# A change to a kernel

A Trainium2 kernel in raw Bass. Each change is traced through the code before it is run; then its result is given, and at the end why.

## The inputs

From the reference program:

~~~python
kernel_name = 'mk_seq_postln_d2_jaxref_r8_d3d2a6'
~~~

The reference program's inputs, by name, type and shape:

~~~text
L0_attn_x: float32 [2, 512, 512]
L0_attn_w_qkv: float32 [512, 768]
L0_attn_w_o: float32 [512, 512]
L0_ffn_bases: int8 [4, 512, 512]
L0_ffn_alphas: float32 [4, 512, 1]
L1_attn_in_proj_w: float32 [18560, 512]
L1_attn_conv_w: float32 [10240, 1, 4]
L1_attn_conv_b: float32 [10240]
L1_attn_dt_bias: float32 [128]
L1_attn_A_log: float32 [128]
L1_attn_D: float32 [128]
L1_attn_norm_w: float32 [8192]
L1_attn_out_w: float32 [512, 8192]
L1_ffn_base_W: float32 [512, 512]
L1_ffn_gate_W: float32 [28, 512]
L1_ffn_lora_A: float32 [28, 8, 512]
L1_ffn_lora_B: float32 [28, 512, 8]
~~~

## The kernel

This version passes the check below. Parts that the changes do not touch are left out, as marked.

~~~python
from contextlib import ExitStack
import numpy as np
import concourse.bass as bass
from concourse import mybir
F32 = mybir.dt.float32
F32R = mybir.dt.float32r
BF16 = mybir.dt.bfloat16
I8 = mybir.dt.int8
U32 = mybir.dt.uint32
ALU = mybir.AluOpType
ACT = mybir.ActivationFunctionType
AX_X = mybir.AxisListType.X
P = 128
SEQS, SEQ, DIM = 2, 512, 512
CHUNKS = SEQS * SEQ // P
CPS = SEQ // P
KT = DIM // P
EPS = 1e-5
HEADS, KV_HEADS, HD = 32, 8, 16
REP = HEADS // KV_HEADS
GROUP_COLS = (REP + 2) * HD
# ... lines 22 to 24 left out
SSM_HEADS, HEAD_P, STATE, GROUPS, TAPS = 128, 64, 128, 8, 4
INNER = SSM_HEADS * HEAD_P
UNIT_HEADS = SSM_HEADS // GROUPS // 2
UNIT = UNIT_HEADS * HEAD_P
UT = UNIT // P
# ... lines 30 to 35 left out
SIDE = EXPERTS + LORA
class Named:
# ... lines 38 to 41 left out
    def ps(self, name, shape, dt=F32):
        return self.ctx.enter_context(self.nc.psum_tensor(name, shape, dt))
    def sem(self, name):
        return self.ctx.enter_context(self.nc.semaphore(name))
def wait(eng, sem, value):
    if not (isinstance(value, int) and value <= 0):
        eng.wait_ge(sem, value)
# ... lines 49 to 52 left out
def over(ap, n):
    p, a = ap.shape
    return ap.unsqueeze(2).to_broadcast([p, a, n])
# ... lines 56 to 60 left out
def attention(nc, d, keep):
    with ExitStack() as ctx:
        n = Named(nc, ctx)
        attn, ident, wq_t = keep["attn"], keep["ident"], keep["wq_t"]
        ITS = SEQS * KV_HEADS
# ... lines 66 to 70 left out
        VCOLS = P // REP
        xT = n.sb("xT0", [P, KT, SEQS * SEQ])
        wqkv = n.sb("wqkv", [P, KT, KV_HEADS * GROUP_COLS])
        qkv = n.sb("qkv", [P, ITS, CPS, GROUP_COLS])
# ... lines 75 to 89 left out
        vs = n.sb("v_ones", [P, 2, CPS, VCOLS])
        mx = n.sb("max_cols", [P, CPS, PAIRS, 64], F32R)
        qT = n.sb("qT", [P, 2, PAIRS, SEQ], F32R)
        kT = n.sb("kT", [P, 2, 2, SEQ], F32R)
# ... lines 94 to 96 left out
        top = n.sb("row_max", [P, CPS, REP])
        inv = n.sb("inv_sum", [P, CPS * REP])
# ... lines 99 to 106 stand in the diff
        consts, weight = n.sem("consts"), n.sem("weight_steps")
        proj_done, proj_out = n.sem("proj_done"), n.sem("proj_out")
# ... lines 109 to 113 left out
        o_out, o_flipped = n.sem("o_out"), n.sem("o_flipped")
# ... lines 115 to 146 left out
        def more(it):
            return not (isinstance(it, int) and it == ITS - 1)
        K_UNITS = [[(0, 0)], [(1, 0), (3, 3 * P)], [(2, 0)]]
        BLOCK_AT = {0: 0, 1: 512, 3: 512 + 3 * P, 2: 1024}
        with nc.Block() as block:
            @block.sync
            def _(sp):
# ... lines 154 to 184 stand in the diff
                        src = qs[:, par, c, 2 * j:2 * j + 2].rearrange("p h n -> p (h n)")
                        last = pe.transpose(pF[0:ROWS, b, c * P:(c + 1) * P], src.bitcast(F32), ident[:])
                    last.then_inc(f_done, 1)
                def flip_k(b, par):
                    for c in range(CPS):
                        src = ks[:, par, c].rearrange("p u n -> p (u n)")
                        last = pe.transpose(pF[0:ROWS, b, c * P:(c + 1) * P], src.bitcast(F32), ident[:])
                    last.then_inc(f_done, 1)
                def flip_max(b):
                    for c in range(CPS):
                        src = mx[:, c].rearrange("p j n -> p (j n)")[:, 0:68]
                        last = pe.transpose(pF[0:68, b, c * P:(c + 1) * P], src.bitcast(F32), ident[:])
                    last.then_inc(f_done, 1)
                def for_maxima(b, par, u):
                    qc, heads = UNITS[u]
                    wide = (qc + 1) * P
                    for i, r in enumerate(heads):
                        last = pe.matmul(pF[:, b, i * wide:(i + 1) * wide], qT[0:ROWS, par, r // 2, qc * P:(qc + 1) * P],
                                         kT[0:ROWS, par, r % 2, 0:wide], start=True, stop=True)
                    last.then_inc(f_done, 1)
                def key_scores(it, par, r):
                    for u, unit in enumerate(K_UNITS):
                        wait(pe, exp_done, it * HEADS_K + r * 3 + u - 2)
                        for j, at in unit:
                            wide = (CPS - j) * P
                            pe.matmul(pK[:, u, at:at + wide], kT[0:STACK, par, r % 2, j * P:(j + 1) * P],
                                      qT[0:STACK, par, r // 2, j * P:], start=True, stop=False)
                            last = pe.matmul(pK[:, u, at:at + P], mask_b[:], ident_b[:], start=False, stop=True)
                        last.then_inc(k_done, 1)
                def values(it, par):
# ... lines 215 to 217 left out
                    for j in range(CPS):
                        at = BLOCK_AT[j]
                        for r in range(REP):
                            last = pe.matmul(pO[r * VCOLS:(r + 1) * VCOLS, j * P:], vs[:, par, j],
                                             probsT[:, r, at:at + (CPS - j) * P], start=j == 0, stop=j == CPS - 1)
                    last.then_inc(pv_done, 1)
                def flip_o(it):
                    pe.wait_ge(o_out, it + 1)
                    for c in range(CPS):
                        last = pe.transpose(pO[:, c * P:(c + 1) * P], oT[:, c * P:(c + 1) * P], ident[:])
# ... lines 228 to 233 left out
                def claim_first(what):
                    p = BODY.index(what) - 4
                    if p > 0:
# ... lines 237 to 246 stand in the diff
                        pe.wait_ge(*claimed(it, what))
                        return bank(what)
                    def maxima(lo, hi):
                        for u in range(lo, hi):
# ... lines 251 to 255 left out
                    if not (isinstance(it, int) and it == 0):
# ... lines 257 to 272 left out
                    values(it, par)
                bodies(pe, body)
# ... lines 275 to 288 stand in the diff
                    for v in range(2):
                        m = act.activation(kT[0:ROWS, 1 - par, v], pF[0:ROWS, bank(("k", 0))], ACT.Copy,
                                           scale=select[0:ROWS, v:v + 1])
                    m.then_inc(f_act, 1)
# ... lines 293 to 300 stand in the diff
                        m = act.activation(qT[MAX_AT:STACK, par, j], pF[64 * j:64 * j + 4, bank(("mx", 0))], ACT.Copy)
                    m.then_inc(f_act, 1)
                    if not (isinstance(it, int) and it == 0):
# ... lines 304 to 307 left out
                    for r in range(REP):
                        for u in range(3):
                            act.wait_ge(k_done, it * HEADS_K + r * 3 + u + 1)
                            wide = 2 * P if u == 2 else 4 * P
                            act.activation(probsT[:, r, u * 512:u * 512 + wide], pK[:, u, 0:wide], ACT.Exp,
# ... lines 313 to 316 left out
            def _(dve):
                dve.wait_ge(in_q, 32)
                done = 0
                for k in range(KT):
                    for q in range(QUANT):
# ... lines 322 to 324 left out
                        dve.tensor_tensor(dst, alphas[:, q], bases[:, k, q], ALU.mult).then_inc(weight, 1)
                        done += 1
                        if q:
                            dve.wait_ge(weight, done)
                            dve.tensor_tensor(wq_t[:, k], wq_t[:, k], wtmp[:], ALU.add).then_inc(weight, 1)
                            done += 1
                for k in range(KT):
                    dve.wait_ge(wo_high, k + 1)
                    dve.tensor_tensor(wo_parts[1][:, k], wo[:, k], wo_parts[0][:, k].bitcast(F32), ALU.subtract).then_inc(wo_low, 1)
                def read_fill(it, what, par):
# ... lines 335 to 339 left out
                    if kind == "max":
                        qc, heads = UNITS[i]
                        wide = (qc + 1) * P
                        for n_, r in enumerate(heads):
                            m = dve.tensor_tensor_reduce(pF[:, b, n_ * wide:(n_ + 1) * wide],
                                                         pF[:, b, n_ * wide:(n_ + 1) * wide],
                                                         row_mask[:, CPS * P - wide:], 1.0, MASKED, ALU.add, ALU.max,
                                                         top[:, qc, r:r + 1])
                        m.then_inc(f_dve, 1)
                    else:
                        dve.tensor_copy(qT[0:ROWS, par, i], pF[0:ROWS, b]).then_inc(f_dve, 1)
                def columns(it):
                    dve.wait_ge(*out_of(it, AHEAD[-1]))
                    at = mx[:, :, :, 0:4].rearrange("p c j (h two) -> p (c j) h two", two=2)
                    src = top[:].rearrange("p c (j h) -> p (c j) h", h=2)
                    high, low = at[:, :, :, 0], at[:, :, :, 1]
                    dve.tensor_scalar(high, src, -1.0, None, ALU.mult).then_inc(max_high, 1)
                    dve.wait_ge(max_high, it + 2)
# ... lines 358 to 364 stand in the diff
                        dst = attn[:, :, it, :]
                    else:
                        dst = attn[:, :, bass.ds(it, 1), :].rearrange("p c a n -> p c (a n)")
                    dve.tensor_tensor(dst.rearrange("p c (r e) -> p c r e", r=REP),
                                      o[:, :, 0:HD].rearrange("p (c r) e -> p c r e", r=REP),
                                      inv[:].rearrange("p (c r) -> p c r", r=REP).unsqueeze(3).to_broadcast([P, CPS, REP, HD]),
                                      ALU.mult).then_inc(norm_done, 1)
# ... lines 372 to 375 left out
                def body(it, par):
# ... lines 377 to 379 left out
                    if not (isinstance(it, int) and it == 0):
# ... lines 381 to 388 left out
            def _(pool):
# ... lines 390 to 412 left out
                pool.tensor_copy(kT[MAX_AT:P], select_max[MAX_AT:P].unsqueeze(1).unsqueeze(3)
                                 .to_broadcast([P - MAX_AT, 2, 2, SEQ])).then_inc(consts, 1)
                pool.wait_ge(consts, 17)
                pool.tensor_copy(ident_b[:], ident[:]).then_inc(consts, 1)
                def rotate(it, par):
                    if isinstance(it, int):
                        src = qkv[:, it]
                    else:
                        src = qkv[:, bass.ds(it, 1)].rearrange("p a c n -> p (a c) n")
                    heads = src[:, :, 0:(REP + 1) * HD].rearrange("p c (h i two) -> p c h i two", h=REP + 1, two=2)
                    even, odd = heads[:, :, :, :, 0], heads[:, :, :, :, 1]
                    shape = [P, CPS, REP + 1, HD // 2]
# ... lines 425 to 432 stand in the diff
                    pool.wait_ge(rope, base + 4)
                    for at, (a, b, op) in enumerate(((0, 1, ALU.subtract), (2, 3, ALU.add))):
# ... lines 435 to 439 left out
                    if not (isinstance(it, int) and it < 2):
# ... lines 441 to 446 left out
                    pool.tensor_tensor(q_high, q_in.unsqueeze(2).to_broadcast([P, CPS * REP, 2, HD]),
                                       one[:].unsqueeze(1).to_broadcast([P, CPS * REP, 2, HD]), ALU.mult).then_inc(rope, 1)
                    for u in range(2):
                        pool.tensor_tensor(k_parts[:, :, 3 * u:3 * u + 3:2], k_twice,
                                           one[:].unsqueeze(1).to_broadcast([P, CPS, 2, HD]), ALU.mult).then_inc(rope, 1)
                    pool.wait_ge(rope, base + 11)
                    pool.tensor_tensor(q_low, q_in, q_high[:, :, 0].bitcast(F32), ALU.subtract).then_inc(rope, 1)
                    pool.tensor_tensor(k_parts[:, :, 1:6:3], k_twice, k_parts[:, :, 0:6:3].bitcast(F32),
                                       ALU.subtract).then_inc(rope, 1)
# ... lines 456 to 461 stand in the diff
    def __init__(self):
        self.first = [("x", j, 0) for j in range(UT)] + [("bc", 0, 0), ("bc", 0, 1), ("bc", 1, 0)]
# ... lines 464 to 485 left out
    def emptied(self, g, k, i, sems):
        flat = [(kk, x) for kk, ev in enumerate(self.steps) for x in ev]
        p = sum(len(e) for e in self.steps[:k]) + i - 2
        if p < 0 and isinstance(g, int) and g == 0:
# ... lines 490 to 512 left out
class Front:
    def __init__(self, nc, n):
# ... lines 515 to 533 left out
        self.bc_w_high, self.bc_w_split = n.sem("bc_w_high"), n.sem("bc_w_split")
# ... lines 535 to 546 left out
    def group_tables(self, sp, tables, last, skips, g, ahead):
# ... lines 548 to 551 left out
        sp.dma_start(self.tab[:, 2], last[:, :, heads].to_broadcast([P, CHUNKS, 2 * UNIT_HEADS])).then_inc(self.in_tables, 16)
        sp.dma_start(self.skip[:], indexed(skips, g, ahead).to_broadcast([P, 2 * UNIT_HEADS])).then_inc(self.in_tables, 16)
    def cums(self, sp, cum_rows, g, k, ahead=0):
# ... lines 555 to 557 left out
    def project(self, pe, event, bank, unit, group):
        kind, j, b = event
        w = self.wx if kind == "x" else self.wbc
        if b == 0 and kind == "x":
            pe.wait_ge(self.x_w_split, unit * UT + j + 1)
        elif b == 0:
            pe.wait_ge(self.bc_w_split, group * 2 + j + 1)
        cols = slice(b * SEQ, (b + 1) * SEQ)
        split_product(pe, self.p_mix[:, bank], [lambda k, i=i: w[:, i, j, k] for i in range(2)],
                      [lambda k, x=x: x[:, k, cols] for x in (self.x_high, self.x_low)], KT).then_inc(self.mix_done, 1)
# ... lines 568 to 594 left out
    def bc_high_part(self, dve, loads, j):
        dve.wait_ge(self.in_raw[j], loads * 16)
        dve.tensor_copy(self.wbc[:, 0, j], self.raw[:, j]).then_inc(self.bc_w_high, 1)
# ... lines 598 to 601 left out
    def bc_low_part(self, pool, g, j):
        pool.wait_ge(self.bc_w_high, g * 2 + j + 1)
        pool.tensor_tensor(self.wbc[:, 1, j], self.raw[:, j], self.wbc[:, 0, j].bitcast(F32),
                           ALU.subtract).then_inc(self.bc_w_split, 1)
class Ahead:
    def __init__(self, nc, n, front):
        self.front = front
        width = DIM + SIDE
# ... lines 610 to 627 left out
        self.norm3 = n.sem("norm3")
# ... lines 629 to 633 left out
    def load_lora(self, sp, w):
        for i, (lo, hi) in enumerate(self.HALVES):
            sp.dma_start(self.lora[0:hi - lo, i], w[lo:hi, :]).then_inc(self.in_b4, 16)
    def high_part(self, act, k):
        act.wait_ge(self.in_w4[k], 16)
        act.activation(self.high[k], self.raw[k], ACT.Copy).then_inc(self.w4_high, 1)
# ... lines 640 to 644 left out
    def moments(self, dve, i, src):
        dve.bn_stats(self.stats[:, i % 2], src).then_inc(self.stats_done, 1)
# ... lines 647 to 649 left out
        dve.tensor_scalar(self.mv[:, i, 1:2], self.mv[:, i, 1:2], EPS, None, ALU.add).then_inc(self.var_done, 1)
# ... lines 651 to 653 left out
    def norm(self, dve, i, dst, sem):
        dve.wait_ge(self.rstd_done, i + 1)
        dve.tensor_scalar(dst, dst, self.mv[:, i, 0:1], self.rstd[:, i:i + 1], ALU.subtract, ALU.mult).then_inc(sem, 1)
def layer0_tail(nc, d, keep):
    with ExitStack() as ctx:
        n = Named(nc, ctx)
        attn, ident, wq_t, acc = keep["attn"], keep["ident"], keep["wq_t"], keep["acc"]
        front = keep["front"]
# ... lines 662 to 675 left out
            w_parts = [keep["wo_parts"], [n1.sb(f"w_lin_{part}", [P, KT, DIM], F32R) for part in ("high", "low")]]
# ... lines 677 to 700 left out
        with nc.Block() as block:
# ... lines 702 to 728 left out
            def _(pe):
# ... lines 730 to 769 left out
                for i in range(2 * CHUNKS):
                    c = i % CHUNKS
                    wait(pe, th_out, i - 1)
                    src = (dt if i < CHUNKS else cum)[:, c * P:(c + 1) * P]
                    pe.transpose(pT[:, i % 2, 0:P], src, ident[:]).then_inc(th_done, 1)
                channels(BEFORE_TABLES, len(PLAN.first))
            @block.scalar
            def _(act):
                for i in range(3 * CHUNKS):
                    if 2 <= i < 2 + KT:
                        act.activation(w_parts[1][0][:, i - 2], wq_t[:, i - 2], ACT.Copy).then_inc(w_lin_high, 1)
                    if i == CHUNKS:
                        act.wait_ge(in_dt, 16)
                        act.activation(dt_high[:], w_dt[:], ACT.Copy).then_inc(w_dt_high, 1)
                    act.wait_ge(flipped, i + 1)
                    src = pT[:, i % 2].rearrange("p (k t) -> p k t", k=KT)
# ... lines 786 to 791 left out
                    act.activation(dst, src, ACT.Copy).then_inc(high2, 1)
# ... lines 793 to 815 left out
                for i in range(2 * CHUNKS):
                    act.wait_ge(th_done, i + 1)
                    act.activation((dtT if i < CHUNKS else cumT)[:, i % CHUNKS], pT[:, i % 2, 0:P],
                                   ACT.Copy).then_inc(th_out, 1)
# ... lines 820 to 822 left out
            def _(dve):
                dve.memset(neg_half[:], -0.5).then_inc(const2, 1)
                dve.memset(ones[:], 1.0).then_inc(const2, 1)
                def residual(i):
# ... lines 827 to 830 left out
                    dve.tensor_tensor(dst[:, c], pM[:, i % 2], res[:, c], ALU.add).then_inc(sum_done, 1)
# ... lines 832 to 836 left out
                    dve.tensor_scalar(ve[:, i:i + 1], mv[:, i, 1:2], EPS, None, ALU.add).then_inc(var_done, 1)
                def norm(i):
# ... lines 839 to 841 left out
                    dve.tensor_scalar(dst[:, c], dst[:, c], mv[:, i, 0:1], rstd[:, i:i + 1],
                                      ALU.subtract, ALU.mult).then_inc(norm_done, 1)
# ... lines 844 to 879 left out
                dve.scalar_tensor_tensor(dt[:], dt[:], 0.0, dabs[:], ALU.max, ALU.add).then_inc(scan, 1)
                dve.wait_ge(scan, 1)
                dve.tensor_scalar(dabs[:], dt[:], head_small[:, 2:3], -1.0, ALU.mult, ALU.mult).then_inc(stats_done, 1)
                dve.wait_ge(stats_done, 4 * CHUNKS + 1)
                dve.wait_ge(const2, 2)
                for c in range(CHUNKS):
                    cols = slice(c * P, (c + 1) * P)
                    dve.tensor_tensor_scan(cum[:, cols], ones[:], dabs[:, cols], 0.0, ALU.mult, ALU.add).then_inc(scan, 1)
# ... lines 888 to 904 left out
class Experts:
# ... lines 906 to 908 left out
        front = keep["front"]
# ... lines 910 to 929 left out
        self.xT = (front.x_low[:].rearrange("p k t -> p (k t)")[:, 0:4 * KT * P]
                   .rearrange("p (a i k t) -> p a i k t", a=2, i=2, k=KT))
        self.norm3, self.const4 = self.ahead.norm3, n.sem("const4")
# ... lines 933 to 961 left out
        for i, (lo, hi) in enumerate(self.ahead.HALVES):
# ... lines 963 to 965 left out
        for i, (lo, hi) in enumerate(self.ahead.HALVES):
# ... lines 967 to 980 left out
    def empty(self, act, c):
        act.wait_ge(self.flipped, c + 1)
        wait(act, self.base_read, c - 1)
        act.activation(self.xT[:, c % 2, 0], self.pT[:, c % 2].rearrange("p (k t) -> p k t", k=KT), ACT.Copy).then_inc(self.high4, 1)
    def empty_side(self, act, c):
        act.wait_ge(self.side_done, c + 1)
        wait(act, self.h_done, c - 1)
        act.activation(self.side[:, c % 2], self.pS[:, c % 2, 0:SIDE], ACT.Copy).then_inc(self.side_out, 1)
# ... lines 989 to 994 left out
        for i, (lo, hi) in enumerate(self.ahead.HALVES):
# ... lines 996 to 1007 left out
    def low(self, dve, c):
        dve.wait_ge(self.high4, c + 1)
        dve.tensor_tensor(self.xT[:, c % 2, 1], self.pT[:, c % 2].rearrange("p (k t) -> p k t", k=KT),
                          self.xT[:, c % 2, 0].bitcast(F32), ALU.subtract).then_inc(self.flip_out, 1)
    def choose(self, dve, c):
# ... lines 1013 to 1029 left out
        dve.tensor_scalar(self.gates[:, par, 0], self.iota[:], p[:, 0:1], p[:, 5:6], ALU.is_equal, ALU.mult).then_inc(self.pick_steps, 1)
        then(dve.tensor_scalar(self.gates[:, par, 1], self.iota[:], p[:, 1:2], p[:, 6:7], ALU.is_equal, ALU.mult), 9)
        dve.scalar_tensor_tensor(self.gates[:, par, 0], self.gates[:, par, 0], 1.0, self.gates[:, par, 1],
                                 ALU.mult, ALU.add).then_inc(self.gate_sum, 1)
        dve.wait_ge(self.gate_sum, c + 1)
        wait(dve, self.hflip, c - 1)
        dve.scalar_tensor_tensor(self.h[:, par].rearrange("p (e r) -> p e r", r=RANK),
                                 self.side[:, par, EXPERTS:].rearrange("p (e r) -> p e r", r=RANK), LORA_SCALE,
                                 over(self.gates[:, par, 0], RANK), ALU.mult, ALU.mult).then_inc(self.h_done, 1)
    def finish(self, dve, c):
        dve.wait_ge(self.base_done, c + 1)
        dve.tensor_tensor(self.z[:, c], self.pB[:, c % 2], self.x3[:, c], ALU.add).then_inc(self.z_done, 1)
# ... lines 1042 to 1053 left out
def mixer(nc, d, keep, out):
    with ExitStack() as ctx:
        n = Named(nc, ctx)
        ident, acc, front, ahead = keep["ident"], keep["acc"], keep["front"], keep["ahead"]
# ... lines 1058 to 1060 left out
        wo = n.sb("w_out", [P, 2, UT, DIM], F32R)
# ... lines 1062 to 1066 left out
        exps = n.sb("group_exps", [P, 3, CHUNKS, 2 * UNIT_HEADS])
# ... lines 1068 to 1071 left out
        state = n.sb("state", [P, UNIT_HEADS, HEAD_P])
# ... lines 1073 to 1075 left out
        xskip = n.sb("x_skip", [P, UNIT_HEADS, HEAD_P])
        sg = n.sb("silu_gate", [P, UNIT])
# ... lines 1078 to 1084 left out
        p_gate_intra, p_inter_state = n.ps("p_gate_intra", [P, 2, 512]), n.ps("p_inter_state", [P, 2, 512])
        p_gate, p_intra = p_gate_intra[:, 0], p_gate_intra[:, 1]
        p_inter, p_state = p_inter_state[:, 0], p_inter_state[:, 1]
# ... lines 1088 to 1097 left out
        xs_done, xdt_done, xskip_done = n.sem("xs_done"), n.sem("xdt_done"), n.sem("xskip_done")
        gate_done, sg_done = n.sem("gate_done"), n.sem("sg_done")
        cb_done = n.sem("cb_done")
        inter_done, carried_done = n.sem("inter_done"), n.sem("carried_done")
        st_done, state_steps, state_done = n.sem("st_done"), n.sem("state_steps"), n.sem("state_done")
        skip_sum = n.sem("skip_sum")
        intra_done, y_sum, y_done = n.sem("intra_done"), n.sem("y_sum"), n.sem("y_done")
        sq_done, ms_done, rms_done = n.sem("sq_done"), n.sem("ms_done"), n.sem("rms_done")
# ... lines 1106 to 1111 left out
        def feeds(c):
            return c % CPS != CPS - 1
        PER_HALF = SEQS * (CPS - 1)
        def n_carries(g, k):
            return g * (2 * PER_HALF) + sum(carries(i % CHUNKS) for i in range(k))
        def n_feeds(g, k):
            return g * (2 * PER_HALF) + sum(feeds(i % CHUNKS) for i in range(k))
        def step(g, k):
            return g * STEPS + k
        def flip_index(g, k, back):
# ... lines 1122 to 1124 left out
            if k % CHUNKS == 0:
                return 0 if isinstance(s, int) and s == 0 else 2 * s
# ... lines 1127 to 1130 left out
        with nc.Block() as block:
            @block.sync
            def _(sp):
                def group(g, first, last):
                    for k in range(STEPS):
# ... lines 1136 to 1150 left out
                            sp.wait_ge(out_split, (g * 2 + half + 1) * UT)
                            front.to_stage(sp, d["w_gate"][:, 1 - half], g, half)
# ... lines 1153 to 1159 stand in the diff
                        if k == CHUNKS - 1 and not last:
                            sp.wait_ge(front.x_w_split, (g * 2 + 2) * UT)
# ... lines 1162 to 1177 left out
            def _(pe):
# ... lines 1179 to 1185 left out
                def flip_y(g, k):
                    s = step(g, k)
                    pe.wait_ge(y_done, s + 1)
# ... lines 1189 to 1192 left out
                def project_out(g, k):
# ... lines 1194 to 1198 left out
                    split_product(pe, p_out[:], [lambda j, i=i: yT[:, i, j] for i in range(2)],
                                  [lambda j, i=i: wo[:, i, j] for i in range(2)], UT).then_inc(out_done, 1)
# ... lines 1201 to 1210 left out
                def group(g, first, last):
                    for k in range(STEPS):
# ... lines 1213 to 1218 left out
                        def conv_event(i, e):
                            pe.wait_ge(*PLAN.emptied(g, k, i, freed))
                            front.project(pe, e, PLAN.parity(k, i), g * 2 + half + 1, g + 1)
# ... lines 1222 to 1239 left out
                        else:
                            project_gate(g, k, cols)
# ... lines 1242 to 1248 stand in the diff
                                conv_event(i, e)
                            if c < CHUNKS - 1:
                                project_out(*before)
                        if feeds(c):
# ... lines 1253 to 1257 left out
                                      start=True, stop=True).then_inc(st_done, 1)
                        if (k + 1) % CPS:
# ... lines 1260 to 1266 stand in the diff
                        m.then_inc(intra_done, 1)
# ... lines 1268 to 1274 stand in the diff
                experts.flip(pe, 1)
                project_out(GROUPS - 1, STEPS - 1)
# ... lines 1277 to 1280 left out
            def _(act):
                def gate_high_part(unit):
                    act.wait_ge(in_staged, unit * 32 + 16)
                    for k in range(KT):
                        act.activation(wg[:, 0, k], staged[:, k], ACT.Copy).then_inc(gate_high, 1)
                def out_high_part(unit, half):
                    act.wait_ge(in_staged, unit * 32 + 32)
                    for j in range(UT):
                        at_ = UT * (TAPS + 1) + j
                        act.activation(wo[:, 0, j], staged[:, j], ACT.Copy, scale=small[:, half, at_:at_ + 1]).then_inc(out_high, 1)
                gate_high_part(0)
                def empty_x(g, k):
                    act.wait_ge(flip_done, flip_index(g, k, False) + 1)
                    wait(act, xskip_done, step(g, k))
                    act.activation(xtok[:].rearrange("p h e -> p (h e)"), p_flip[:], ACT.Copy).then_inc(flip_out, 1)
                def empty_y(g, k):
# ... lines 1297 to 1299 left out
                    act.activation(yT[:, 0].rearrange("p j t -> p (j t)"), p_flip[:], ACT.Copy).then_inc(y_high, 1)
                def square_y(g, k):
                    act.activation(y[:, k % 2], y[:, k % 2], ACT.Square,
                                   accum_out=ssq[:, k // CHUNKS, k % CHUNKS:k % CHUNKS + 1]).then_inc(sq_done, 1)
                def keep_half(g, k):
                    act.wait_ge(out_done, step(g, k) + 1)
                    act.activation(half_out[:, k % CHUNKS], p_out[:], ACT.Copy).then_inc(out_free, 1)
                def group_exps(g):
                    act.wait_ge(logs_done, g * 4 + 4)
                    wait(act, carried_done, n_carries(g, 0))
# ... lines 1310 to 1318 left out
                def silu_gate(g, k):
                    s = step(g, k)
                    act.wait_ge(gate_done, s + 1)
                    wait(act, y_done, s)
                    act.activation(sg[:], p_gate[:], ACT.Silu).then_inc(sg_done, 1)
# ... lines 1324 to 1395 left out
            def _(dve):
                dve.memset(neg_half[:], -0.5).then_inc(const3, 1)
                def out_low_part(unit, half):
                    for j in range(UT):
                        at_ = UT * (TAPS + 1) + j
                        dve.wait_ge(out_high, unit * UT + j + 1)
                        dve.scalar_tensor_tensor(wo[:, 1, j], staged[:, j], small[:, half, at_:at_ + 1],
                                                 wo[:, 0, j].bitcast(F32), ALU.mult, ALU.subtract).then_inc(out_split, 1)
                def decay_logs(g):
                    dve.wait_ge(in_tables, g * 64 + 64)
                    dve.tensor_copy(logs[:, 0], tab[:, 0]).then_inc(logs_done, 1)
                    dve.tensor_scalar(neg[:], tab[:, 0], -1.0, None, ALU.mult).then_inc(logs_done, 1)
                    dve.tensor_copy(logs[:, 2], tab[:, 2]).then_inc(logs_done, 1)
                    dve.tensor_tensor(logs[:, 1], tab[:, 2], tab[:, 0], ALU.subtract).then_inc(logs_done, 1)
                def arguments(s, k):
# ... lines 1411 to 1413 left out
                    mine = slice(half * UNIT_HEADS, (half + 1) * UNIT_HEADS)
                    dve.tensor_tensor(decay[:, k % 2], cumB[:], over(logs[:, 0, c, mine], P), ALU.min).then_inc(arg_done, 1)
# ... lines 1416 to 1423 left out
                def mean_square(g, k):
                    c = k % CHUNKS
                    at_ = g * CHUNKS + c
                    dve.wait_ge(sq_done, step(g, k) + 1)
                    dve.tensor_scalar(mean_sq[:, c, 0:1], ssq[:, 0, c:c + 1], ssq[:, 1, c:c + 1], 1.0 / GROUP_W,
                                      ALU.add, ALU.mult).then_inc(ms_done, 1)
                    dve.wait_ge(ms_done, at_ * 2 + 1)
                    dve.tensor_scalar(mean_sq[:, c, 1:2], mean_sq[:, c, 0:1], EPS, None, ALU.add).then_inc(ms_done, 1)
                def out_sum(g, k):
# ... lines 1433 to 1436 left out
                    dve.scalar_tensor_tensor(acc[:, c], p_out[:], rms[:, c:c + 1], acc[:, c],
                                             ALU.mult, ALU.add).then_inc(out_free, 1)
                    dve.wait_ge(out_free, step(g, k) + 1)
                    dve.scalar_tensor_tensor(acc[:, c], half_out[:, c], rms[:, c:c + 1], acc[:, c],
                                             ALU.mult, ALU.add).then_inc(both_done, 1)
                def make_y(g, k):
                    s, c = step(g, k), k % CHUNKS
                    dve.wait_ge(intra_done, s + 1)
                    if carries(c):
# ... lines 1446 to 1458 stand in the diff
                        ahead.moments(dve, i, acc[:, i])
                        if i:
                            ahead.norm(dve, i - 1, acc[:, i - 1], ahead.norm3)
                def group(g, first, last):
# ... lines 1463 to 1466 left out
                    for k in range(STEPS):
                        half, c = divmod(k, CHUNKS)
                        s = step(g, k)
                        mine = slice(half * UNIT_HEADS, (half + 1) * UNIT_HEADS)
# ... lines 1471 to 1473 left out
                        if half == 0:
# ... lines 1475 to 1477 left out
                            dve.tensor_tensor(cb[:, c], p_mix[:, bank, P:2 * P], causal[:], ALU.mult).then_inc(cb_done, 1)
                        if c == 1:
                            arguments(s + 1, k + 1)
                        if k == 0:
                            dve.wait_ge(exps_done, g + 1)
                            dve.wait_ge(group_done, g * 3 + 1)
                            dve.tensor_tensor(dtend[:], dtg[:], exps[:, 1], ALU.mult).then_inc(group_done, 1)
# ... lines 1485 to 1489 left out
                        if c == 0:
                            arguments(s + 1, k + 1)
# ... lines 1492 to 1504 stand in the diff
                            dve.wait_ge(exp_done, s + 1)
                            decay_logs(g + 1)
# ... lines 1507 to 1520 left out
                        taps_of(events)
                        if summed and c:
# ... lines 1523 to 1531 stand in the diff
                            nf = n_feeds(g, k)
# ... lines 1533 to 1540 stand in the diff
                                dve.tensor_tensor(flat, p_state[:], flat, ALU.add).then_inc(state_done, 1)
                            else:
                                dve.tensor_copy(flat, p_state[:]).then_inc(state_done, 1)
                        make_y(g, k)
                        if summed and c == 0:
# ... lines 1546 to 1551 stand in the diff
                out_sum(GROUPS - 1, STEPS - 2)
                mean_square(GROUPS - 1, STEPS - 1)
# ... lines 1554 to 1563 left out
            def _(pool):
# ... lines 1565 to 1578 left out
                def skip_part(s, mine):
                    wait(pool, y_sum, s)
                    pool.tensor_tensor(xskip[:], xtok[:], over(dg[:, mine], HEAD_P), ALU.mult).then_inc(xskip_done, 1)
                def group(g, first, last):
                    for k in range(STEPS):
                        half, c = divmod(k, CHUNKS)
                        s = step(g, k)
                        mine = slice(half * UNIT_HEADS, (half + 1) * UNIT_HEADS)
# ... lines 1587 to 1589 left out
                        if feeds(c):
                            wait(pool, st_done, n_feeds(g, k))
                            pool.tensor_tensor(xs[:], xtok[:], over(dtend[:, c, mine], HEAD_P),
                                               ALU.mult).then_inc(xs_done, 1)
                        wait(pool, intra_done, s)
                        pool.tensor_tensor(xdt[:], xtok[:], over(dtg[:, c, mine], HEAD_P),
                                           ALU.mult).then_inc(xdt_done, 1)
                        if c:
                            skip_part(s, mine)
# ... lines 1599 to 1601 left out
                        pool.tensor_tensor(decay[:, k % 2], decay[:, k % 2],
                                           cb[:, c].unsqueeze(1).to_broadcast([P, UNIT_HEADS, P]),
                                           ALU.mult).then_inc(decay_done, 1)
                        if c == 0:
                            skip_part(s, mine)
# ... lines 1607 to 1612 left out
                        if last and k == 2 * CHUNKS - 1:
                            for i in range(KT):
# ... lines 1615 to 1623 stand in the diff
                groups(pool, group)
                inverse_rms(GROUPS - 1, STEPS - 1)
                pool.wait_ge(inter_done, n_carries(GROUPS, 0))
# ... lines 1627 to 1630 left out
def build(nc, d, out):
    cum_rows = nc.dram_tensor("cum_rows", [GROUPS, 2, CHUNKS, UNIT_HEADS * P], F32, kind="Internal").ap()
    last_row = nc.dram_tensor("last_row", [1, CHUNKS, SSM_HEADS], F32, kind="Internal").ap()
    token_tables = nc.dram_tensor("token_tables", [P, 2, CHUNKS, SSM_HEADS], F32, kind="Internal").ap()
    with ExitStack() as ctx:
# ... lines 1636 to 1644 left out
        keep["attn"] = n.sb("attn", [P, CPS, SEQS * KV_HEADS, REP * HD])
        keep["wq_t"] = n.sb("wq_t", [P, KT, DIM])
        with ExitStack() as lasting:
            with ExitStack() as early:
                n0 = Named(nc, early)
                keep["x0"] = n0.sb("x0", [P, CHUNKS, DIM], side="right")
                keep["wo_parts"] = [n0.sb(f"w_o_{part}", [P, KT, DIM], F32R, side="right") for part in ("high", "low")]
# ... lines 1652 to 1707 left out
~~~

## The check

Each version is built for the chip and then run in the instruction-level simulator with its race detector on. The run must end, and the outputs must be finite and agree with the reference within bounds. A version can fail by a data race, a semaphore race, a deadlock, NaN or inf, wrong values, a read of memory that it has not written, or a refusal by the build. The simulator fills memory that was never written with NaN and refuses most reads of bytes that still belong to an earlier tile.

## Change 1, to the kernel above

~~~diff
--- before.py
+++ after.py
@@ -99,8 +99,8 @@
         oT = n.sb("oT", [P, SEQ])
         x0, wo, wo_parts = keep["x0"], keep["acc"][:, 0:KT], keep["wo_parts"]
         pF = n.ps("pF", [P, 4, 512])
-        pK = n.ps("pK", [P, 3, 512])
-        pO = n.ps("pO", [P, 512])
+        pKO = n.ps("pKO", [P, 4, 512])
+        pK, pO = pKO[:, 0:3], pKO[:, 3]
         in_first, in_second = [n.sem(f"in_first{k}") for k in range(KT)], n.sem("in_second")
         in_tab, in_q = n.sem("in_tab"), n.sem("in_q")
         in_wo, in_x0, wo_high, wo_low = n.sem("in_wo"), n.sem("in_residual"), n.sem("w_o_high_done"), n.sem("w_o_low_done")
@@ -154,31 +154,36 @@
                 for k in range(KT):
                     sp.dma_start(xT[:, k, 0:SEQ], d["xT"][k * P:(k + 1) * P, 0:SEQ]).then_inc(in_first[k], 16)
                     sp.dma_start(wqkv[:, k], d["wqkv"][k * P:(k + 1) * P, :]).then_inc(in_first[k], 16)
-                sp.dma_start(xT[:, :, SEQ:], d["xT"].rearrange("(k p) t -> p k t", p=P)[:, :, SEQ:]).then_inc(in_second, 16)
                 sp.dma_start(cos[:], d["cos"]).then_inc(in_tab, 16)
                 sp.dma_start(sin[:], d["sin"]).then_inc(in_tab, 16)
                 sp.dma_start(bases[:], d["bases"].rearrange("(k p) q o -> p k q o", p=P)).then_inc(in_q, 16)
                 sp.dma_start(alphas[:].rearrange("p q o -> p (q o)"),
                              d["alphas"].to_broadcast([P, QUANT * DIM])).then_inc(in_q, 16)
+                sp.dma_start(xT[:, :, SEQ:], d["xT"].rearrange("(k p) t -> p k t", p=P)[:, :, SEQ:]).then_inc(in_second, 16)
                 sp.dma_start(wo, d["w_o"].rearrange("(k p) n -> p k n", p=P)).then_inc(in_wo, 16)
                 sp.dma_start(x0[:], d["x"].rearrange("(c p) n -> p c n", p=P)).then_inc(in_x0, 16)
                 sp.wait_ge(in_x0, 16)
             @block.tensor
             def _(pe):
                 width = KV_HEADS * GROUP_COLS
-                for c in range(CHUNKS):
+                PARTS = ((0, 512), (512, width))
+                def project(c, parts):
                     if c == CPS:
                         pe.wait_ge(in_second, 16)
-                    if c >= 2:
+                    if c % CPS >= 2 and parts[0] == PARTS[0]:
                         pe.wait_ge(proj_out, c - 1)
-                    for lo, hi in ((0, 512), (512, width)):
+                    bank_of = pF if c < CPS else pKO
+                    for lo, hi in parts:
                         for k in range(KT):
                             if c == 0 and lo == 0:
                                 pe.wait_ge(in_first[k], 32)
-                            last = pe.matmul(pF[:, 2 * (c % 2) + lo // 512, 0:hi - lo], xT[:, k, c * P:(c + 1) * P],
+                            last = pe.matmul(bank_of[:, 2 * (c % 2) + lo // 512, 0:hi - lo], xT[:, k, c * P:(c + 1) * P],
                                              wqkv[:, k, lo:hi], start=k == 0, stop=k == KT - 1)
-                    last.then_inc(proj_done, 1)
-                pe.wait_ge(proj_out, CHUNKS)
+                    if parts[-1] == PARTS[1]:
+                        last.then_inc(proj_done, 1)
+                for c in range(CPS + 2):
+                    project(c, PARTS)
+                pe.wait_ge(proj_out, CPS)
                 pe.wait_ge(consts, CONSTS)
                 def flip_q(b, par, j):
                     for c in range(CPS):
@@ -237,10 +242,14 @@
                         pe.wait_ge(*out_of(-1, BODY[p]))
                     return bank(what)
                 stacks(-1, 1, claim_first)
+                project(CPS + 2, PARTS)
                 pe.wait_ge(*out_of(-1, ("q", 1)))
                 pe.wait_ge(*out_of(-1, ("k", 0)))
                 for u in range(len(UNITS)):
                     for_maxima(claim_first(("max", u)), 0, u)
+                    if u in (3, 5):
+                        project(CPS + 3, PARTS[u // 2 - 1:u // 2])
+                pe.wait_ge(proj_out, CHUNKS)
                 def body(it, par):
                     ahead = more(it)
                     def claim(what):
@@ -275,14 +284,18 @@
                 flip_o(ITS - 1)
             @block.scalar
             def _(act):
-                for c in range(CHUNKS):
+                def empty_projection(c):
                     act.wait_ge(proj_done, c + 1)
-                    src = pF[:, 2 * (c % 2):2 * (c % 2) + 2].rearrange("p a n -> p (a n)")[:, 0:KV_HEADS * GROUP_COLS]
+                    src = (pF if c < CPS else pKO)[:, 2 * (c % 2):2 * (c % 2) + 2].rearrange("p a n -> p (a n)")
                     act.activation(qkv[:, c // CPS * KV_HEADS:(c // CPS + 1) * KV_HEADS, c % CPS],
-                                   src.rearrange("p (g n) -> p g n", g=KV_HEADS), ACT.Copy).then_inc(proj_out, 1)
-                act.wait_ge(in_wo, 16)
-                for k in range(KT):
-                    act.activation(wo_parts[0][:, k], wo[:, k], ACT.Copy).then_inc(wo_high, 1)
+                                   src[:, 0:KV_HEADS * GROUP_COLS].rearrange("p (g n) -> p g n", g=KV_HEADS),
+                                   ACT.Copy).then_inc(proj_out, 1)
+                for c in range(CPS + 2):
+                    empty_projection(c)
+                    if c >= 2:
+                        if c == 2:
+                            act.wait_ge(in_wo, 16)
+                        act.activation(wo_parts[0][:, c - 2], wo[:, c - 2], ACT.Copy).then_inc(wo_high, 1)
                 act.wait_ge(consts, CONSTS)
                 def masked_keys(it, par):
                     act.wait_ge(f_done, filled(it, ("k", 0)))
@@ -293,8 +306,10 @@
                 def empty_o(it):
                     act.wait_ge(pv_done, it + 1)
                     wait(act, o_flipped, it)
-                    act.activation(oT[:], pO[:], ACT.Copy).then_inc(o_out, 1)
+                    act.activation(oT[:], pO, ACT.Copy).then_inc(o_out, 1)
                 masked_keys(-1, 1)
+                empty_projection(CPS + 2)
+                empty_projection(CPS + 3)
                 def body(it, par):
                     act.wait_ge(f_done, filled(it, ("mx", 0)))
                     for j in range(PAIRS):
@@ -358,7 +373,7 @@
                     dve.scalar_tensor_tensor(low, src, -1.0, high.bitcast(F32), ALU.mult, ALU.subtract).then_inc(max_done, 1)
                 def normalise(it):
                     dve.wait_ge(o_flipped, it + 1)
-                    o = pO[:].rearrange("p (a e) -> p a e", e=VCOLS)
+                    o = pO.rearrange("p (a e) -> p a e", e=VCOLS)
                     dve.reciprocal(inv[:], o[:, :, HD]).then_inc(inv_done, 1)
                     dve.wait_ge(inv_done, it + 1)
                     if isinstance(it, int):
@@ -425,8 +440,8 @@
                     co = cos[:].unsqueeze(2).to_broadcast(shape)
                     si = sin[:].unsqueeze(2).to_broadcast(shape)
                     base = it * ROPE
-                    if isinstance(it, int) and it < 2:
-                        pool.wait_ge(proj_out, CPS if it == 0 else CHUNKS)
+                    if isinstance(it, int) and it == 0:
+                        pool.wait_ge(proj_out, CPS)
                     wait(pool, rope, base)
                     for n_, (a, t) in enumerate(((even, co), (odd, si), (even, si), (odd, co))):
                         pool.tensor_tensor(prod[:, n_], a, t, ALU.mult).then_inc(rope, 1)
@@ -456,6 +471,8 @@
                     if not (isinstance(it, int) and it < 2):
                         pool.wait_ge(pv_done, it - 1)
                     pool.tensor_copy(vs[:, par, :, 0:HD], src[:, :, (REP + 1) * HD:]).then_inc(v_done, 1)
+                    if isinstance(it, int) and it == 1:
+                        pool.wait_ge(proj_out, CHUNKS)
                 pool.wait_ge(in_tab, 32)
                 bodies(pool, rotate)
 class Plan:
@@ -1153,7 +1170,7 @@
                         if 2 <= c < 2 + UT and not (last and half):
                             unit = g * 2 + half + 1
                             if c < 4 and half:
-                                sp.wait_ge(front.bc_w_split, g * 2 + 4)
+                                sp.wait_ge(front.bc_w_split, g * 2 + 3 + c - 2)
                             else:
                                 sp.wait_ge(front.x_w_split, unit * UT + max(c - 3, 0))
                             front.to_raw(sp, d["w_x"][:, 1 - half], g, half, c - 2)
@@ -1242,7 +1259,7 @@
                             flip_y(*before)
                             if carries(c):
                                 pe.wait_ge(state_done, n_feeds(g, k))
-                                wait(pe, carried_done, n_carries(g, k))
+                                wait(pe, skip_sum, n_carries(g, k))
                                 pe.matmul(p_inter[:], BC[:, 1, cols], state[:].rearrange("p h e -> p (h e)"),
                                           start=True, stop=True).then_inc(inter_done, 1)
                             for i, e in convs:
@@ -1260,7 +1277,7 @@
                             flip_x(g, k + 1)
                         pe.wait_ge(decay_done, s + 1)
                         pe.wait_ge(xdt_done, s + 1)
-                        wait(pe, y_sum, s)
+                        wait(pe, y_done, s)
                         for h in range(UNIT_HEADS):
                             m = pe.matmul(p_intra[:, h * HEAD_P:(h + 1) * HEAD_P], decay[:, k % 2, h], xdt[:, h],
                                           start=True, stop=True)
@@ -1268,7 +1285,7 @@
                         if c == CHUNKS - 1:
                             project_out(*before)
                 groups(pe, group)
-                pe.wait_ge(carried_done, n_carries(GROUPS, 0))
+                pe.wait_ge(skip_sum, n_carries(GROUPS, 0))
                 experts.flip(pe, 0)
                 flip_y(GROUPS - 1, STEPS - 1)
                 pe.wait_ge(state_done, n_feeds(GROUPS, 0))
@@ -1446,13 +1463,12 @@
                         dve.wait_ge(skip_sum, n_carries(g, k) + 1)
                     else:
                         dve.wait_ge(xskip_done, s + 1)
-                    yk = y[:, k % 2]
-                    wait(dve, sq_done, s - 1)
-                    dve.tensor_tensor(yk, p_intra[:], xskip[:].rearrange("p h e -> p (h e)"),
+                    dve.tensor_tensor(p_intra[:], p_intra[:], xskip[:].rearrange("p h e -> p (h e)"),
                                       ALU.add).then_inc(y_sum, 1)
                     dve.wait_ge(sg_done, s + 1)
+                    wait(dve, sq_done, s - 1)
                     dve.wait_ge(y_sum, s + 1)
-                    dve.tensor_tensor(yk, yk, sg[:], ALU.mult).then_inc(y_done, 1)
+                    dve.tensor_tensor(y[:, k % 2], p_intra[:], sg[:], ALU.mult).then_inc(y_done, 1)
                 def ahead_norm(k):
                     for i in ahead.NORMED[k]:
                         dve.wait_ge(both_done, (GROUPS - 1) * CHUNKS + i + 1)
@@ -1492,13 +1508,15 @@
                         if carries(c):
                             nc_ = n_carries(g, k)
                             dve.wait_ge(inter_done, nc_ + 1)
-                            wait(dve, sq_done, s - 1)
-                            carried = y[:, k % 2].rearrange("p (h e) -> p h e", h=UNIT_HEADS)
-                            dve.tensor_tensor(carried, p_inter[:].rearrange("p (h e) -> p h e", h=UNIT_HEADS),
-                                              over(exps[:, 0, c, mine], HEAD_P), ALU.mult).then_inc(carried_done, 1)
+                            carried = p_inter[:].rearrange("p (h e) -> p h e", h=UNIT_HEADS)
+                            dve.tensor_tensor(carried, carried, over(exps[:, 0, c, mine], HEAD_P),
+                                              ALU.mult).then_inc(carried_done, 1)
                             dve.wait_ge(carried_done, nc_ + 1)
                             dve.wait_ge(xskip_done, s + 1)
-                            dve.tensor_tensor(xskip[:], xskip[:], carried, ALU.add).then_inc(skip_sum, 1)
+                            dve.tensor_tensor(xskip[:], carried, xskip[:], ALU.add).then_inc(skip_sum, 1)
+                            if feeds(c):
+                                dve.tensor_tensor(state[:], state[:], over(exps[:, 2, c, mine], HEAD_P),
+                                                  ALU.mult).then_inc(state_steps, 1)
                         if not (first and k == 0) and before[1] >= CHUNKS:
                             mean_square(*before)
                         if k == STEPS - 1 and not last:
@@ -1523,9 +1541,6 @@
                             out_sum(*before)
                         if 3 <= c < 3 + UT and not (last and half):
                             front.x_high_part(dve, g * 5 + 4 + 3 * half + (c - 3) // 2, c - 3)
-                        if k == CHUNKS + 1 and not last:
-                            for j in range(2):
-                                front.bc_high_part(dve, g * 5 + 6, j)
                         if c == 0:
                             out_low_part(g * 2 + half, half)
                         if feeds(c):
@@ -1533,8 +1548,6 @@
                             flat = state[:].rearrange("p h e -> p (h e)")
                             dve.wait_ge(st_done, nf + 1)
                             if carries(c):
-                                dve.tensor_tensor(state[:], state[:], over(exps[:, 2, c, mine], HEAD_P),
-                                                  ALU.mult).then_inc(state_steps, 1)
                                 per = SEQS * (CPS - 2)
                                 before_ = sum(feeds(i % CHUNKS) and carries(i % CHUNKS) for i in range(k))
                                 dve.wait_ge(state_steps, g * (2 * per) + before_ + 1)
@@ -1546,6 +1559,8 @@
                             out_sum(*before)
                         if last and k >= 2 * CHUNKS - 4:
                             ahead_norm(k)
+                        if half and c in (1, 2) and not last:
+                            front.bc_high_part(dve, g * 5 + 6, c - 1)
                 groups(dve, group)
                 y_low_part(GROUPS - 1, STEPS - 1)
                 experts.low(dve, 0)
@@ -1615,9 +1630,8 @@
                                 ahead.low_part(pool, i, gate_done)
                         if 3 <= c < 3 + UT and not (last and half):
                             front.x_low_part(pool, g * 2 + half + 1, c - 3)
-                        if k == CHUNKS + 1 and not last:
-                            for j in range(2):
-                                front.bc_low_part(pool, g + 1, j)
+                        if half and c in (1, 2) and not last:
+                            front.bc_low_part(pool, g + 1, c - 1)
                         if c == CHUNKS - 1 and not (last and half):
                             pool.wait_ge(gate_done, s + 1)
                             gate_low_part(g * 2 + half + 1)
~~~

### Trace

1. Inventory.
   - `pKO` (4 banks) replaces `pK` (3) and `pO` (1).
   - SP: the `in_second` load moves behind the tables.
   - PE: `project(c, parts)`. Chunks 0-3 use `pF`, 4-7 use `pKO`. Chunks 6 and 7 run after `stacks` and among the first maxima. The `proj_out` waits become `CPS`, then `CHUNKS`.
   - ACT: six empties with the `wo_parts` copies between them, then two after `masked_keys`.
   - `pO` is used as an AP. The Pool `proj_out` wait moves to the end of rotate(1).
   - Mixer SP: a `bc_w_split` threshold.
   - PE: `skip_sum` and `y_done` replace `carried_done` and `y_sum`, and `skip_sum` also replaces the tail wait.
   - DVE: the y sum is in place in `p_intra`, the carried product in place in `p_inter`, and the state scaling comes earlier.
   - `bc_high_part`/`bc_low_part` are split over c = 1, 2.

2. Space and shapes. `pF` has 4 banks and `pKO` 4, the same 8 as before. `pK = pKO[:, 0:3]` is still indexed `pK[:, u, ...]`, u at most 2. `pO = pKO[:, 3]` is [P, 512] and takes `pO[r * VCOLS:..., j * P:]` and `.rearrange("p (a e) -> p a e")`. For odd c the empty's source is banks 2-3, flattened to 1024 columns and cut to 8*96 = 768. Legal.

3. Can a projection overwrite a bank that is not emptied? Bank pair `2 * (c % 2)`.
   - c=0, 1: pF pairs, fresh.
   - c=2 waits `proj_out` 1, c=3 waits 2, so chunks 0 and 1 are out.
   - c=4, 5: pKO pairs, fresh.
   - c=6 (6%4=2) waits 5, so chunk 4 is out. c=7 waits 6, so chunk 5 is out.

   ACT empties in order and increments on completion. These counts close it. `stacks` fills pF after `proj_out` 4, when chunks 2 and 3 are out.

4. Is chunk 7 whole, with one increment? At u=3, `u // 2` is 1 and the slice is `PARTS[0:1]`: it waits and does not increment. At u=5 it is `PARTS[1:2]`: no wait, and `parts[-1] == PARTS[1]` increments. Four heads over widths 128 to 512 need 5120 columns, at least 10 units of one bank, so u=5 exists. `proj_done` ends at 8. Each part is a complete start/stop group in its own bank.

5. Who uses pKO next? `key_scores` of it=0 has thresholds -2, -1, 0 for r=0, which emit no wait. The new `pe.wait_ge(proj_out, CHUNKS)` before the bodies closes it for banks 0-2, and equally for `values` in bank 3. ACT reads of chunk 6 (banks 0-1) beside PE writes of chunk 7 (banks 2-3) touch different banks, and the maxima are in pF.

6. Can the prologue deadlock? ACT: empties 0-5, with a wait on `in_wo`, a DMA that waits for nothing. DVE's `wo_high` waits get 4 increments at c=2..5 (`c - 2` = 0..3, KT=4). ACT then does `masked_keys`, which needs the PE flip of k, which needs Pool rotate(0), which needs `proj_out` 4. Empty 6 needs PE `project(6)`, which needs `proj_out` 5, already made. Empty 7 needs u=5, whose claims need DVE reads of earlier maxima and the q and k reads; nothing printed there needs ACT body 0. No cycle shows. `in_second` is waited at c=4, before every second-half read.

7. Does Pool read qkv too early? The empty writes `qkv[:, c // CPS * KV_HEADS: ...]`, so its 0-7 come from chunks 0-3. Rotate(0) and rotate(1) need only `proj_out` 4. At the end of rotate(1) Pool waits 8, before any it from 8 on. The old code tested it=1 as an int, so this branch is taken. Pool waiting there needs PE's u=5, which needs only rotate(0)'s output. The later writes go to disjoint bytes. Whether something in lines 75-89 shares bytes with xT or wqkv is left out; nothing printed shows it.

8. Mixer, `p_inter`. DVE multiplies PSUM in place (fp32, one PSUM input, the other SBUF), waits `carried_done`, then adds `carried` and xskip. The last reader of p_inter increments `skip_sum`. The next inter matmul waits `skip_sum` at `n_carries(g, k)`, the count of all earlier carries. At the tail `n_carries(GROUPS, 0)` comes before `experts.flip(pe, 0)`. The removed `sq_done` wait guarded y, which this op no longer writes. `p_state` is another bank.

9. `p_intra`. y_sum writes in place, then `y_sum` at s+1 is waited and the product is read into `y[:, k % 2]`. PE's next intra waits `y_done` s, the last reader. Is y protected? `wait(dve, sq_done, s - 1)` still stands before its write, covering the square of step s-2. xskip's last read is the y_sum op, and `skip_part` waits `y_sum` s. Gate is in bank 0 and intra in bank 1, so ACT's silu read and DVE do not meet. Can PE's new wait cycle? y_done of s-1 needs the gate and intra of s-1, both issued in earlier PE steps.

10. State scaling. It runs after `inter_done` nc_+1, so PE's read of state is over; that matmul had waited `state_done`, so the previous add has landed too. The later add waits `state_steps` g*8 + before_ + 1 (per = 2*2 = 4). For g=0: k=1 gives 1, k=2 gives 2, k=5 gives 3, and the last one in the group, k=14, gives 8. One increment occurs per step with feeds and carries, under the same conditions. Are the exps overwritten early? The last read of `exps[:, 2]` is at k=14, and DVE waits its completion before k=15's carried, whose `carried_done` gates the next `group_exps`.

11. bc parts. `bc_w_split` starts group g at 2g+2. Pool at k=9 makes 2g+3 (j=0) and at k=10 makes 2g+4 (j=1). SP at c=2 waits `g * 2 + 3 + c - 2` = 2g+3, so raw[0] is free; at c=3 it waits 2g+4, so raw[1] is free. The low part follows the high part through `bc_w_high`, so both reads are over. The in_raw count 5g+6 is waited before load 7 can be issued, so no increments mix.

12. Is there a cycle through the later position? DVE now does the high part after `make_y(k)`. make_y(9) needs intra, silu and xskip of k=9; Pool issues xskip and decay before its `bc_low_part`, so Pool's wait is satisfied. SP's wait at k=11 needs DVE's k=10, which needs the cumulative rows of about step 11. Their place in SP's loop is left out, but the old wait at k=10 on DVE's k=9 had the same distance. PE's bc events wait 2g+3 and 2g+4; a j=1 event at k=10 before the intra matmul would hang. The plan is left out. C of the first sequence is read until k=11, and the x weights split in half 1 are ready only from k=11, so bc events are likely later than that. Not closed by a printed line.

13. Neighbours. DVE operands stay fp32 in PSUM, and the Trainium skill allows 4-byte DVE writes there with one PSUM tensor input. Tail users of p_intra come after `flip_y`, whose `y_done` wait covers the last read; Pool's tail wait on `inter_done` still follows the last state write.

14. Weighing. No printed line shows a fault. The riskiest new access is projection of chunks 6 and 7 in the banks that scores and values use next, closed by `pe.wait_ge(proj_out, CHUNKS)`. Next is the in-place `p_intra`, closed by `wait(pe, y_done, s)`. The remaining doubt is a deadlock through the unseen plan or SP order. The forecast is a pass.

Verdict before the run: it passes the check (chance of passing: 83 in 100).

### Result

The version passed the check. It also gave the right result on a Trainium2 chip.

## Why change 1 passed

A near version failed with a data race:

~~~text
PsumBankConflict: PSUM bank conflict (core 0): PE WRITE(p_inter_state) and the earlier DVE READ(p_inter_state) both use PSUM bank 4, partitions 0-31, and nothing orders them: the earlier instruction is DVE instruction #2694 and engine PE is only synchronized with DVE instructions through #2693.
Prior Instruction I-21255 : DVE TensorTensor wait:S[xskip_done]>=128 out=[dt.float32@x_skip_set:[[512, 128], [1, 512]]] in=[dt.float32@p_inter_state_set:[[1024, 128], [1, 512]], dt.float32@x_skip_set:[[512, 128], [1, 512]]] op=AluOpType.add  update:S[skip_sum]++1
[cut]
~~~

From that version to this one:

~~~diff
--- before.py
+++ after.py
@@ -1286,5 +1286,5 @@
                             project_out(*before)
                 groups(pe, group)
-                pe.wait_ge(carried_done, n_carries(GROUPS, 0))
+                pe.wait_ge(skip_sum, n_carries(GROUPS, 0))
                 experts.flip(pe, 0)
                 flip_y(GROUPS - 1, STEPS - 1)
~~~

The easiest place to break is the tail of the mixer. The change leaves the carried product in `p_inter`, so `carried_done` now marks only the multiply. The last reader is the next DVE instruction, `dve.tensor_tensor(xskip[:], carried, xskip[:], ALU.add)`, which increments `skip_sum`.

After the groups, PE goes on to `experts.flip(pe, 0)`. The message shows a PE write into `p_inter_state`, so it is likely this flip. In this version `pe.wait_ge(skip_sum, n_carries(GROUPS, 0))` holds PE until all 8 * 12 = 96 adds are over.

The near version waited on `carried_done` there. Its message names the add itself as the earlier reader: it updates `skip_sum` and waits `xskip_done` >= 128, which is step 127, the last of 8 * 16. PE was ordered only through DVE #2693, likely the multiply; the read is #2694, in bank 4.

The rule comes from the message: PE and DVE use one bank and partitions 0-31 with nothing ordering them. The Trainium skill's PSUM page agrees, asking for a semaphore guard by bank and quadrant. Inside the loop `wait(pe, skip_sum, n_carries(g, k))` does the same work. Before the change `carried_done` was enough, because the multiply wrote `y` and was the last reader of `p_inter`.

The trace in hindsight. The forecast was right. Step 8 decided it: it names the op that raises `skip_sum` as the last reader of `p_inter` and places the tail wait before `experts.flip(pe, 0)`. Step 14 ranked the `pKO` projections and `p_intra` as riskier, and did not list this wait. 

Step 12 left open a deadlock through the unseen plan and SP order; the run ended, which settles that for this program. Step 13's claim about tail users of `p_intra`, and the doubt in step 7 about shared bytes, rested on left-out lines; the checker reported no race there, and the chip's right result was a separate run.

To carry over. When a product is left in PSUM instead of SBUF, the bank gains a later reader: make every wait that frees the bank, the one after the loop included, cover that last reader, as `skip_sum` does here.
